# A change to a kernel

A Trainium2 kernel in Tile for eight cores. Each change is traced through the code before it is run; then its result is given, and at the end why.

## The inputs

From the reference program:

~~~python
kernel_name = 'mk_seq_preln_d2_jaxref_r8_026ea9'
~~~

The reference program's inputs, by name, type and shape, before any split over the cores:

~~~text
L0_attn_x: bfloat16 [2, 1024, 128]
L0_attn_W_Q: bfloat16 [16, 64, 128]
L0_attn_b_Q: bfloat16 [16, 64]
L0_attn_W_K: bfloat16 [16, 64, 128]
L0_attn_b_K: bfloat16 [16, 64]
L0_attn_W_V: bfloat16 [16, 64, 128]
L0_attn_b_V: bfloat16 [16, 64]
L0_attn_W_O: bfloat16 [16, 128, 64]
L0_attn_b_O: bfloat16 [128]
L0_ffn_wg_red: bfloat16 [16, 128]
L0_ffn_wg: bfloat16 [8, 16]
L0_ffn_w1: bfloat16 [8, 128, 512]
L0_ffn_b1: bfloat16 [8, 512]
L0_ffn_w2: bfloat16 [8, 512, 128]
L0_ffn_b2: bfloat16 [8, 128]
L1_attn_fc1_w: bfloat16 [128, 128]
L1_attn_fc1_b: bfloat16 [128]
L1_attn_in_proj_w: bfloat16 [512, 128]
L1_attn_conv_w: bfloat16 [256, 4]
L1_attn_conv_b: bfloat16 [256]
L1_attn_x_proj_w: bfloat16 [40, 256]
L1_attn_dt_proj_w: bfloat16 [256, 8]
L1_attn_dt_proj_b: bfloat16 [256]
L1_attn_A_log: bfloat16 [256, 16]
L1_attn_D: bfloat16 [256]
L1_attn_out_proj_w: bfloat16 [128, 256]
L1_attn_fc2_w: bfloat16 [128, 128]
L1_attn_fc2_b: bfloat16 [128]
L1_ffn_gate_w: bfloat16 [8, 128]
L1_ffn_gate_b: bfloat16 [8]
L1_ffn_rms_w: bfloat16 [8]
L1_ffn_w1: bfloat16 [8, 128, 256]
L1_ffn_b1: bfloat16 [8, 256]
L1_ffn_w2: bfloat16 [8, 256, 128]
L1_ffn_b2: bfloat16 [8, 128]
~~~

## The kernel

This version passes the check below. Parts that the changes do not touch are left out, as marked.

~~~python
import ml_dtypes
import numpy as np
import concourse.bass as bass
from concourse import mybir
BF = mybir.dt.bfloat16
F32 = mybir.dt.float32
I32 = mybir.dt.int32
AF = mybir.ActivationFunctionType
ALU = mybir.AluOpType
AX = mybir.AxisListType
ET = mybir.EngineType
G8 = [list(range(8))]
M_LIM = 6.25
C_LIM = 200.0
def input_shard_spec():
    q4 = ("core_b", "hbm")
    return {
        "L0_attn_x": ("core_a", None, None),
        "L1_attn_dt_proj_w": (q4, None),
        "L1_attn_dt_proj_b": (q4,),
        "L1_attn_A_log": (q4, None),
        "L1_attn_D": (q4,),
    }
# ... lines 24 to 27 left out
    for cc in range(64):
# ... lines 29 to 43 left out
def kernel(tc, ins, outs):
    nc = tc.nc
    V, S, P, T, SP = nc.vector, nc.scalar, nc.gpsimd, nc.tensor, nc.sync
    I = {k.replace("L0_", "a_").replace("L1_", "b_"): v[(slice(None),) * len(v.shape)] for k, v in ins.items()}
# ... lines 48 to 55 left out
    ):
        def big(name="big", dt=F32):
            return PS.tile([128, 1024], dt, tag="big", bufs=2, name=name)
        def acc(name="acc"):
            return PS.tile([128, 512], F32, tag="acc", bufs=2, name=name)
        def sm(name="sm", dt=F32):
            return PS.tile([128, 512 if dt == F32 else 1024], dt, tag="sm", bufs=2, name=name)
        def wt(shape, dt, name):
            return W.tile(shape, dt, name=name)
        ones = wt([128, 128], BF, "ones")
        V.memset(ones[:], 1.0)
        def warm(n):
            wp = sm("warm")
            for _ in range(n):
                T.matmul(wp[:].rearrange("p (a b) -> p a b", a=4), lhsT=ones[:], rhs=ones[:].unsqueeze(1).to_broadcast([128, 4, 128]), start=True, stop=True)
# ... lines 71 to 79 left out
        S.dma_start(out=wk[:], in_=I["a_attn_W_K"].rearrange("(a h) (k two) d -> (h k) a (two d)", a=4, two=2))
        S.dma_start(out=wq[:], in_=I["a_attn_W_Q"].rearrange("(a h) (k two) d -> (h k) a (two d)", a=4, two=2))
        S.dma_start(out=ident[:], in_=cst["ident"][:, :])
        S.preload_act_table_set("natural_log_exp_and_others")
        bq = wt([4, 128, 2], BF, "bq")
        P.dma_start(out=bq[:], in_=I["a_attn_b_Q"].rearrange("(a h) (k two) -> a (h k) two", a=4, two=2))
# ... lines 86 to 88 left out
        P.dma_start(out=hmask[:], in_=cst["hmask"][:, :])
# ... lines 90 to 109 left out
        b2 = wt([8, 128], BF, "b2")
# ... lines 111 to 175 left out
        eps = wt([128, 1], F32, "eps")
# ... lines 177 to 187 left out
        V.memset(e4[:, 4:5], 1.0)
        yz = wt([64, 2, 1024], BF, "yz")
        P.memset(yz[:], 0.0)
        vpid = V.partition_id()
        vb = V.snap(vpid // 4)
        tpid = T.partition_id()
        tb = T.snap(tpid // 4)
        eidx = wt([128, 8], F32, "eidx")
        for e in range(8):
            P.memset(eidx[:, e : e + 1], float(8 - e))
        def stats(src, n, name):
            st = K.tile([128, n, 6], F32, name=name + "st", tag=f"lnst{n}")
            mv = K.tile([128, n, 2], F32, name=name + "mv", tag=f"lnmv{n}", bufs=4)
            for i in range(n):
                V.bn_stats(out=st[:, i, :], in_=src[i])
            for i in range(n):
                V.bn_aggr(out=mv[:, i, :], in_=st[:, i, :])
            return mv
        def rstd_act(mv, n, name):
            rs = K.tile([128, n], F32, name=name + "rs", tag=f"lnrs{n}", bufs=4)
            S.activation(out=rs[:], in_=mv[:, :, 1], func=AF.Ln, bias=eps[:])
            S.activation(out=rs[:], in_=rs[:], func=AF.Exp, scale=-0.5)
            return rs
        def newton(v, n, name):
            y = K.tile([128, n], F32, name=name + "ny", tag=f"ny{n}")
            t = K.tile([128, n], F32, name=name + "nt", tag=f"nt{n}")
            steps = [
                lambda: V.tensor_scalar(out=y[:].bitcast(I32), in0=v.bitcast(I32), scalar1=1, scalar2=None, op0=ALU.logical_shift_right),
                lambda: V.tensor_scalar(out=y[:].bitcast(I32), in0=y[:].bitcast(I32), scalar1=-1, scalar2=0x5F3759DF, op0=ALU.mult, op1=ALU.add),
            ]
            for _ in range(2):
                steps += [
                    lambda: V.tensor_mul(t[:], y[:], y[:]),
                    lambda: V.scalar_tensor_tensor(out=t[:], in0=t[:], scalar=-0.5, in1=v, op0=ALU.mult, op1=ALU.mult),
                    lambda: V.scalar_tensor_tensor(out=y[:], in0=t[:], scalar=1.5, in1=y[:], op0=ALU.add, op1=ALU.mult),
                ]
            return y, steps
        def run(*lists):
            lists = [list(x) for x in lists]
            while any(lists):
                for x in lists:
                    if x:
                        x.pop(0)()
        def apply(dst, src, mv, rs, i):
            V.tensor_scalar(out=dst, in0=src, scalar1=mv[:, i, 0:1], scalar2=rs[:, i : i + 1], op0=ALU.subtract, op1=ALU.mult)
        xnT = [wt([128, 256], BF, f"xnT{j}") for j in range(4)]
        M = wt([128, 16, 128], BF, "M")
        cb = wt([128, 16], F32, "cb")
        def make_m():
# ... lines 237 to 245 left out
            return mps
        def evac_m(mps, a0, a1):
            for g in range(2):
                S.copy(M[:].rearrange("p (a h) d -> p h a d", h=4)[:, 2 * g : 2 * g + 2, a0:a1],
                       mps[g][:].rearrange("p (h a d) -> p h a d", h=2, a=4)[:, :, a0:a1])
        def ln1_stats(j):
            return stats([xb[j][:, i, :] for i in range(2)], 2, f"l1{j}")
        def ln1_apply(j, mv, rs, eng):
            xn = K.tile([128, 2, 128], BF, name=f"xn{j}", tag="xn", bufs=4)
            for i in range(2):
                eng.tensor_scalar(out=xn[:, i, :], in0=xb[j][:, i, :], scalar1=mv[:, i, 0:1], scalar2=rs[:, i : i + 1],
                                  op0=ALU.subtract, op1=ALU.mult)
            return xn
        def ln1_T(j, xn, eng):
            tp = sm("tp", BF)
            for i in range(2):
                T.transpose(tp[:, i * 128 : i * 128 + 128], xn[:, i, :], ident[:])
            (S.copy if eng is S else V.tensor_copy)(xnT[j][:], tp[:, 0:256])
        Yall = wt([128, 32, 128], BF, "Yall")
        def make_y(i):
            qh, hq = i // 4, i % 4
            yp = sm("yp")
            for h in range(4):
                T.matmul(yp[:, h * 128 : h * 128 + 128], lhsT=M[:, 4 * hq + h, :], rhs=xnT[0][:, qh * 128 : qh * 128 + 128], start=True, stop=True)
            V.tensor_add(Yall[:, 4 * i : 4 * i + 4, :], yp[:].rearrange("p (h q) -> p h q", h=4), cb[:, 4 * hq : 4 * hq + 4].unsqueeze(2).to_broadcast([128, 4, 128]))
        warm(5)
        mps = make_m()
# ... lines 273 to 277 left out
        bp = sm("bqp", BF)
# ... lines 279 to 284 left out
        bqb = wt([128, 2, 4, 4], BF, "bqb")
        V.tensor_tensor(out=bqb[:], in0=bqT[:].unsqueeze(3).to_broadcast([128, 2, 4, 4]), in1=hmask[:].unsqueeze(1).unsqueeze(1).to_broadcast([128, 2, 4, 4]), op=ALU.mult)
        ln1_T(0, xn1[0], V)
        cps = sm("cps")
# ... lines 289 to 292 left out
        V.tensor_copy(cb[:], cps[:, 0:16])
        make_y(0)
        warm(2)
        mv1[2] = ln1_stats(2)
        rs1[2] = rstd_act(mv1[2], 2, "l12")
        evac_m(mps, 1, 4)
        ln1_T(1, xn1[1], S)
        mv1[3] = ln1_stats(3)
        rs1[3] = rstd_act(mv1[3], 2, "l13")
        xn1[2] = ln1_apply(2, mv1[2], rs1[2], V)
        xn1[3] = ln1_apply(3, mv1[3], rs1[3], V)
        wvT = wt([128, 1024], BF, "wvT")
        def make_wvT():
            wp = sm("wvp", BF)
            for a in range(8):
                T.transpose(wp[:, a * 128 : a * 128 + 128], wv[:, a, :], ident[:])
            S.copy(wvT[:].rearrange("d (p a) -> d a p", a=8), wp[:].rearrange("d (a p) -> d a p", a=8))
        def make_v(st):
            for i in range(2):
# ... lines 312 to 322 left out
        def flag_a():
            for a in range(2):
                m = K.tile([128, 8, 128], F32, name="msq", tag="dA", bufs=4)
                P.tensor_mul(m[:], M[:, 8 * a : 8 * a + 8, :], M[:, 8 * a : 8 * a + 8, :])
                msq.append(m)
        def flag_b(a):
            V.reduce_sum(fs[:, 8 * a : 8 * a + 8], msq[a][:], axis=AX.X)
        def flag_c():
            V.tensor_scalar_mul(fs[:, 0:16], fs[:, 0:16], 1.0 / M_LIM)
            V.scalar_tensor_tensor(out=fs[:, 16:32], in0=cb[:], scalar=1.0 / C_LIM, in1=cb[:], op0=ALU.mult, op1=ALU.mult)
        def flag_d():
            fp = sm("fp")
            T.matmul(fp[0:1, 0:32], lhsT=onesf[:], rhs=fs[:], start=True, stop=True)
            fm = wt([1, 1], F32, "fm")
            V.reduce_max(fm[:], fp[0:1, 0:32], axis=AX.X)
            V.tensor_scalar(out=flg[:], in0=fm[:], scalar1=1.0, scalar2=None, op0=ALU.is_gt)
        woT = wt([128, 8, 128], BF, "woT")
        crow = wt([1, 128], BF, "crow")
# ... lines 341 to 351 left out
        def prep_crow_a():
            cp = sm("cp")
            for a in range(8):
                T.matmul(cp[:, 0:1], lhsT=woT[:, a, :], rhs=bvT[:, a : a + 1], start=(a == 0), stop=(a == 7))
            V.tensor_copy(ccol[:], cp[:, 0:1])
        def prep_crow_b():
            cp = sm("cpr")
            T.matmul(cp[0:1, 0:128], lhsT=ccol[:], rhs=ident[:], start=True, stop=False)
            T.matmul(cp[0:1, 0:128], lhsT=ones[0:1, 0:1], rhs=bo[:], start=False, stop=True)
            V.tensor_copy(crow[:], cp[0:1, 0:128])
        WgT = wt([128, 8], F32, "WgT")
        wgf = wt([8, 16], F32, "wgf")
        wgn = wt([8, 1], F32, "wgn")
        def prep_gate_a():
            V.tensor_copy(wgf[:], wg[:])
            wgsq = wt([8, 16], F32, "wgsq")
            V.tensor_mul(wgsq[:], wgf[:], wgf[:])
            V.reduce_sum(wgn[:], wgsq[:], axis=AX.X)
            V.tensor_scalar_max(wgn[:], wgn[:], 1e-8)
        def prep_gate_s():
            S.activation(out=wgn[:], in_=wgn[:], func=AF.Ln)
            S.activation(out=wgn[:], in_=wgn[:], func=AF.Exp, scale=-0.5)
        wgrf = wt([16, 128], F32, "wgrf")
        wguT = wt([16, 8], F32, "wguT")
        def prep_gate_b():
            V.tensor_scalar_mul(wgf[:], wgf[:], wgn[:])
            V.tensor_copy(wgrf[:], wgr[:])
        def prep_gate_c():
            gp = sm("gp")
            T.transpose(gp[0:16, 0:8], wgf[:], identf[0:8, 0:8])
            V.tensor_copy(wguT[:], gp[0:16, 0:8])
        def prep_gate_d():
            gp = sm("gp2")
            T.matmul(gp[:, 0:8], lhsT=wgrf[:], rhs=wguT[:], start=True, stop=True)
            V.tensor_copy(WgT[:], gp[:, 0:8])
# ... lines 387 to 394 left out
        def prep_conv_a():
            P.tensor_copy(f1b5[:, 0:4], fc1b[:].to_broadcast([128, 4]))
            mp = sm("inpT", BF)
            for ct in range(2):
                T.transpose(mp[:, ct * 128 : ct * 128 + 128], inpx[:, ct, :], ident[:])
            T.transpose(mp[:, 256:320], inpz[:], ident[0:64, 0:64])
            V.tensor_copy(inpT[:], mp[:, 0:256])
            V.tensor_copy(zT[:], mp[:, 256:320])
        def prep_conv_b():
            mp = sm("WxTp")
            T.matmul(mp[:, 0:256], lhsT=fc1[:], rhs=inpT[:], start=True, stop=True)
# ... lines 406 to 414 left out
        def prep_conv_d():
            mp = sm("bLp")
            T.matmul(mp[0:5, 0:256], lhsT=f1b5[:], rhs=inpT[:], start=True, stop=False)
            T.matmul(mp[0:5, 0:256], lhsT=e4[:], rhs=convb[:], start=False, stop=True)
            V.tensor_mul(biasL[:, 64:320], mp[0:5, 0:256], cw5[:])
            V.tensor_mul(biasL[:, 0:64], mp[0:5, 192:256], cw5[:, 192:256])
        def prep_conv_e():
            mp = sm("bTp")
            for n in range(2):
                for ct in range(2):
                    c0 = (64 if n == 0 else 0) + ct * 128
                    T.matmul(mp[:, 2 * n + ct : 2 * n + ct + 1], lhsT=biasL[0:5, c0 : c0 + 128], rhs=ineg[:, 3:4], start=True, stop=True)
            V.tensor_copy(biasT[:], mp[:, 0:4])
        xpTs = wt([128, 4, 40], BF, "xpTs")
        Bl = wt([128, 4, 8, 16], BF, "Bl")
        Cl = wt([128, 4, 8, 16], BF, "Cl")
        WdT = wt([128, 4, 64], BF, "WdT")
        def vcol(v):
            return (64 if v < 2 else 0) + (v % 2) * 128
# ... lines 434 to 445 left out
        def prep_dt():
            mp = sm("dtp")
            for v in range(4):
                T.matmul(mp[:, v * 64 : v * 64 + 64], lhsT=xpw[0:8, vcol(v) : vcol(v) + 128], rhs=dtwT[:], start=True, stop=True)
            V.tensor_copy(WdT[:].rearrange("p a b -> p (a b)"), mp[:, 0:256])
# ... lines 451 to 479 left out
        def prep_out_b():
            mp = sm("wofp")
            for j in range(4):
                T.matmul(mp[0:64, j * 128 : j * 128 + 128], lhsT=outp[:, j * 64 : j * 64 + 64], rhs=fc2T[:], start=True, stop=True)
            S.copy(Wof[:].rearrange("p a d -> p (a d)"), mp[0:64, :])
        Ob = [wt([128, 4, 64], BF, f"Ob{i}") for i in range(8)]
        OT = wt([128, 8, 256], BF, "OT")
        x1 = wt([128, 2, 128], F32, "x1")
# ... lines 488 to 490 left out
        gm = [wt([128, 8], F32, f"gm{i}") for i in range(2)]
        gsub = [wt([128, 8], F32, f"gsub{i}") for i in range(2)]
        score = [wt([128, 1], F32, f"score{i}") for i in range(2)]
        gmT = [wt([8, 128], BF, f"gmT{i}") for i in range(2)]
        def norm_quad(i, op, width=4):
            rc = K.tile([128, 4, 1], F32, name="rc", tag="rc")
            ov = op[:, 0:260].rearrange("p (h k) -> p h k", h=4)
            V.reciprocal(rc[:], ov[:, :, 64:65])
            V.tensor_mul(Ob[i][:], ov[:, :, 0:64], rc[:].to_broadcast([128, 4, 64]))
        def ot_quad(i):
            qh, hq = i // 4, i % 4
            tp = sm("otp", BF)
            for a in range(2):
                T.transpose(tp[:, a * 128 : a * 128 + 128], Ob[i][:, 2 * a : 2 * a + 2, :].rearrange("p h k -> p (h k)"), ident[:])
            V.tensor_copy(OT[:, 2 * hq : 2 * hq + 2, qh * 128 : qh * 128 + 128], tp[:, 0:256].rearrange("p (a q) -> p a q", a=2))
        def chain_a(qh):
            ap_ = sm("ap_")
            for hp in range(8):
                T.matmul(ap_[:, 0:128], lhsT=OT[:, hp, qh * 128 : qh * 128 + 128], rhs=woT[:, hp, :], start=(hp == 0), stop=False)
            T.matmul(ap_[:, 0:128], lhsT=ones[0:1, :], rhs=crow[:], start=False, stop=True)
            V.tensor_add(x1[:, qh, :], ap_[:, 0:128], xb[0][:, qh, :])
            return stats([x1[:, qh, :]], 1, f"l2{qh}")
        def chain_b(qh, mv, fast, beside=()):
            if fast:
                rs = rstd_act(mv, 1, f"l2{qh}")
            else:
                ve = K.tile([128, 1], F32, name="ve", tag="ve")
                rs, steps = newton(ve[:], 1, f"l2{qh}")
                run([lambda: V.tensor_scalar_add(ve[:], mv[:, :, 1], 1e-5)] + steps, beside)
            xn2 = K.tile([128, 128], F32, name="xn2", tag="xn2")
            apply(xn2[:], x1[:, qh, :], mv, rs, 0)
            return xn2
        def chain_c(qh, xn2):
            tp = sm("x2T")
            T.transpose(tp[:, 0:128], xn2[:], identf[:])
            V.tensor_copy(x2Tb[qh][:], tp[:, 0:128])
            V.tensor_copy(x2Tf[qh][:], tp[:, 0:128])
        def chain_d(qh):
            gp = sm("glog")
            T.matmul(gp[:, 0:8], lhsT=x2Tf[qh][:], rhs=WgT[:], start=True, stop=True)
            lm = K.tile([128, 1], F32, name="lm", tag="lm")
            V.reduce_max(lm[:], gp[:, 0:8], axis=AX.X)
            eq = K.tile([128, 8], F32, name="eq", tag="eq")
            V.scalar_tensor_tensor(out=eq[:], in0=gp[:, 0:8], scalar=lm[:], in1=eidx[:], op0=ALU.is_equal, op1=ALU.mult)
            V.tensor_scalar(out=gsub[qh][:], in0=gp[:, 0:8], scalar1=lm[:], scalar2=None, op0=ALU.subtract)
            first = K.tile([128, 1], F32, name="first", tag="first")
            V.reduce_max(first[:], eq[:], axis=AX.X)
            V.tensor_scalar(out=gm[qh][:], in0=eq[:], scalar1=first[:], scalar2=None, op0=ALU.is_equal)
            return None
        def chain_e(qh, fast):
            if fast:
                S.activation(out=gsub[qh][:], in_=gsub[qh][:], func=AF.Exp)
                V.reduce_sum(score[qh][:], gsub[qh][:], axis=AX.X)
            else:
                S.activation(out=gsub[qh][:], in_=gsub[qh][:], func=AF.Tanh, scale=0.5)
                V.tensor_scalar(out=gsub[qh][:], in0=gsub[qh][:], scalar1=-1.0, scalar2=1.0, op0=ALU.mult, op1=ALU.add)
                V.reciprocal(gsub[qh][:], gsub[qh][:])
                V.reduce_sum(score[qh][:], gsub[qh][:], axis=AX.X)
                V.tensor_scalar(out=score[qh][:], in0=score[qh][:], scalar1=2.0, scalar2=-8.0, op0=ALU.mult, op1=ALU.add)
            V.reciprocal(score[qh][:], score[qh][:])
            V.tensor_scalar_mul(gm[qh][:], gm[qh][:], score[qh][:])
        def chain_f(qh):
            gp = sm("gmT")
            T.transpose(gp[0:8, 0:128], gm[qh][:], identf[:])
            V.tensor_copy(gmT[qh][:], gp[0:8, 0:128])
        ops = {}
        def qk(it):
            sc = big("sc")
            for i in range(2):
                T.matmul(sc[:, i * 512 : i * 512 + 512], lhsT=xnT[it % 4][:, i * 128 : i * 128 + 128],
                         rhs=Yall[:, it // 4 * 4 : it // 4 * 4 + 4, :].rearrange("p h q -> p (h q)"), start=True, stop=True)
            return sc
# ... lines 563 to 575 left out
        st_ = {}
        misc = {
# ... lines 578 to 586 left out
            12: [lambda: prep_wo(1), prep_gate_b],
            13: [lambda: make_y(4), lambda: ot_quad(1)],
            14: [prep_gate_c, lambda: flag_b(0), prep_crow_a],
            15: [prep_crow_b],
            16: [prep_gate_d, lambda: ot_quad(2)],
            17: [lambda: make_y(5), lambda: flag_b(1)],
            18: [flag_c],
            19: [lambda: ot_quad(3), prep_A],
            20: [lambda: st_.update(mv=chain_a(0))],
            21: [lambda: make_y(6), lambda: st_.update(xn2=chain_b(0, st_["mv"], True))],
            22: [lambda: ot_quad(4), flag_d],
            23: [lambda: chain_c(0, st_["xn2"])],
            24: [lambda: make_y(7), prep_conv_a],
            25: [lambda: chain_d(0)],
            26: [lambda: chain_e(0, True), prep_conv_b],
            27: [lambda: ot_quad(5), lambda: chain_f(0)],
            28: [prep_conv_d],
            29: [prep_xp],
# ... lines 605 to 609 left out
        for it in range(32):
            E = K.tile([128, 2, 512], BF, name="E", tag="row", bufs=13)
# ... lines 612 to 623 left out
        def slow_attention():
            with tc.For_i(0, 16) as i:
                op = acc("sop")
                for h in range(2):
                    ss = big("ss")
                    for j in range(4):
                        T.matmul(ss[:, j * 256 : j * 256 + 256], lhsT=Yall[:, bass.ds(2 * i + h, 1), :].rearrange("p o q -> p (o q)"), rhs=xnT[j][:],
                                 start=True, stop=True)
                    nm = K.tile([128, 1], F32, name="nm", tag="nm")
                    V.reduce_max(nm[:], ss[:], axis=AX.X)
                    V.tensor_scalar_mul(nm[:], nm[:], -0.125)
                    Eq = K.tile([128, 1024], BF, name="Eq", tag="row", bufs=13)
                    S.activation(out=Eq[:], in_=ss[:], func=AF.Exp, scale=0.125, bias=nm[:])
                    tp = sm("etp", BF)
                    for st in range(8):
                        T.transpose(tp[:, st * 128 : st * 128 + 128], Eq[:, st * 128 : st * 128 + 128], ident[:])
                    Et = K.tile([128, 8, 128], BF, name="Et", tag="row", bufs=13)
                    V.tensor_copy(Et[:].rearrange("p a b -> p (a b)"), tp[:])
                    for st in range(8):
                        T.matmul(op[:, h * 65 : h * 65 + 65], lhsT=Et[:, st, :], rhs=vaug[:, st, bass.ds((i % 8) * 2 + h, 1), :].rearrange("p o k -> p (o k)"),
                                 start=(h == 0 and st == 0), stop=(st == 7), skip_group_check=True)
                rc = K.tile([128, 2, 1], F32, name="src", tag="src")
                ov = op[:, 0:130].rearrange("p (h k) -> p h k", h=2)
                V.reciprocal(rc[:], ov[:, :, 64:65])
                so = K.tile([128, 2, 64], BF, name="so", tag="so")
                V.tensor_mul(so[:], ov[:, :, 0:64], rc[:].to_broadcast([128, 2, 64]))
                tp = sm("sotp", BF)
                T.transpose(tp[:, 0:128], so[:].rearrange("p h k -> p (h k)"), ident[:])
                V.tensor_copy(OT[:].rearrange("p a q -> p (a q)")[:, bass.ds((i % 8) * 256 + (i // 8) * 128, 128)], tp[:, 0:128])
            tp = sm("obp", BF)
            for a in range(2):
                T.transpose(tp[:, a * 128 : a * 128 + 128], OT[:, 6 + a, 128:256], ident[:])
            V.tensor_copy(Ob[7][:].rearrange("p h k -> p (h k)"), tp[:, 0:256])
            mv = chain_a(0)
            chain_c(0, chain_b(0, mv, True))
            chain_d(0)
            chain_e(0, True)
            chain_f(0)
        with tc.If(rv > 0, preferred_fallthrough_block=False):
            slow_attention()
        S.preload_act_table_set("gelu_and_others")
        hTs = {}
        accs = [[wt([128, 128], F32, f"moe{i}{o}") for o in range(2)] for i in range(2)]
        def moe_mm1(s):
            qh, ep = s // 4, s % 4
            hps = big("hps")
            for o in range(2):
                T.matmul(hps[:, o * 512 : o * 512 + 512], lhsT=b1r[64 * o : 64 * o + 4, ep, :], rhs=blk[64 * o : 64 * o + 4, :], start=True, stop=True,
                         tile_position=(64 * o, 0))
            for o in range(2):
                for t in range(4):
                    c = o * 512 + t * 128
                    T.matmul(hps[:, c : c + 128], lhsT=w1[ep][:, o, t * 128 : t * 128 + 128], rhs=x2Tb[qh][:], start=False, stop=True,
                             skip_group_check=True)
            hT = K.tile([128, 1024], BF, name="hT", tag="row", bufs=13)
            S.activation(out=hT[:], in_=hps[:], func=AF.Gelu)
            hTs[s] = hT
        def moe_mm2(s):
            qh, ep = s // 4, s % 4
            yp = acc("yp0")
            if ep == 0:
                T.matmul(yp[:, 256:384], lhsT=gmT[qh][:], rhs=b2[:], start=True, stop=True)
            for o in range(2):
                for t in range(4):
                    T.matmul(yp[:, o * 128 : o * 128 + 128], lhsT=hTs[s][:, o * 512 + t * 128 : o * 512 + t * 128 + 128],
                             rhs=w2[ep][:, o * 4 + t, :], start=(t == 0), stop=(t == 3))
            def stt(o):
                V.scalar_tensor_tensor(out=accs[qh][o][:], in0=yp[:, o * 128 : o * 128 + 128], scalar=gm[qh][:, 2 * ep + o : 2 * ep + o + 1],
                                       in1=accs[qh][o][:], op0=ALU.mult, op1=ALU.add)
            a0, a1 = accs[qh]
            if ep == 0:
                return [lambda: V.tensor_add(a0[:], yp[:, 256:384], x1[:, qh, :]),
                        lambda: V.tensor_scalar_mul(a1[:], yp[:, 128:256], gm[qh][:, 1:2]), lambda: stt(0)]
            if ep == 3:
                return [lambda: stt(0),
                        lambda: V.scalar_tensor_tensor(out=x2[:, qh, :], in0=yp[:, 128:256], scalar=gm[qh][:, 7:8], in1=a0[:], op0=ALU.mult, op1=ALU.add)]
            return [lambda: stt(0), lambda: stt(1)] + ([lambda: V.tensor_add(a0[:], a0[:], a1[:])] if ep == 2 else [])
        x3T = [wt([128, 128], BF, f"x3T{i}") for i in range(2)]
        ev = wt([128, 8, 256], BF, "ev")
        def ln3(qh, fast, beside=()):
            mv = stats([x2[:, qh, :]], 1, f"l3{qh}")
            if fast:
                rs = rstd_act(mv, 1, f"l3{qh}")
            else:
                ve = K.tile([128, 1], F32, name="ve3", tag="ve")
                rs, steps = newton(ve[:], 1, f"l3{qh}")
                run([lambda: V.tensor_scalar_add(ve[:], mv[:, :, 1], 1e-5)] + steps, beside)
            xn3 = K.tile([128, 128], BF, name="xn3", tag="xn3")
            apply(xn3[:], x2[:, qh, :], mv, rs, 0)
            return xn3
        def ln3_t(qh, xn3):
            tp = sm("x3T", BF)
            T.transpose(tp[:, 0:128], xn3[:], ident[:])
            V.tensor_copy(x3T[qh][:], tp[:, 0:128])
        moe_mm1(0)
        ot_quad(7)
        moe_mm1(1)
        mv = chain_a(1)
        warm(2)
        s0 = moe_mm2(0)
        moe_mm1(2)
        s1 = moe_mm2(1)
        xn2 = chain_b(1, mv, False, s0 + s1)
        moe_mm1(3)
        chain_c(1, xn2)
        run(moe_mm2(2))
        chain_d(1)
        moe_mm1(4)
        chain_e(1, False)
        run(moe_mm2(3))
        moe_mm1(5)
        chain_f(1)
        s0 = moe_mm2(4)
        moe_mm1(6)
        s1 = moe_mm2(5)
        xn3 = ln3(0, False, s0 + s1)
        moe_mm1(7)
        S.preload_act_table_set("natural_log_exp_and_others")
        ln3_t(0, xn3)
        run(moe_mm2(6))
        run(moe_mm2(7))
        xn3 = ln3(1, True)
        S.preload_act_table_set("silu_and_others")
        warm(4)
        ln3_t(1, xn3)
        with tc.collective(replica_groups=G8, shared_outs=[ev[:]], sems=2) as cc:
            for qh in range(2):
# ... lines 751 to 754 left out
        prep_out_b()
        warm(4)
        xs = ev[:].rearrange("p r f -> p (r f)")
        u = wt([128, 2, 2, 512], BF, "u")
# ... lines 759 to 762 left out
        def seq(t0, cnt):
            return xs[:, bass.ds(tb * 1024 + t0, cnt)]
        def conv(n, ct, o):
            c0 = vcol(2 * n + ct)
            for w in (3, 2, 1, 0):
# ... lines 768 to 777 left out
        for m in range(2):
            S.activation(out=zs[64 * m : 64 * m + 64, :], in_=zp[0:64, m * 512 : m * 512 + 512], func=AF.Silu, bias=bz[0:64, :])
        conv(1, 0, acc("up10"))
        conv(1, 1, big("up11"))
        S.preload_act_table_set("natural_log_exp_and_others")
        for ct in range(2):
            for n in range(2):
                T.matmul(dp[64 * n : 64 * n + 64, :], lhsT=WdT[:, 2 * n + ct, :], rhs=u[:, n, ct, :], start=False, stop=(ct == 1), skip_group_check=True)
        sp1 = wt([128, 512], F32, "sp1")
        S.activation(out=sp1[:], in_=dp[:], func=AF.Exp)
        S.activation(out=sp1[:], in_=sp1[:], func=AF.Ln, bias=1.0)
        dt = wt([128, 512], BF, "dt")
        V.scalar_tensor_tensor(out=dt[:], in0=dp[:], scalar=88.0, in1=sp1[:], op0=ALU.max, op1=ALU.min)
        du = wt([128, 512], BF, "du")
        for n in range(2):
            r = slice(64 * n, 64 * n + 64)
            V.tensor_mul(du[r, :], dt[r, :], u[r, n, 0, :])
        Bb = wt([128, 1024], BF, "Bb")
        Cb = wt([128, 1024], BF, "Cb")
        def bc(dst, lw):
            bp = big("bp")
            for n in range(2):
                for ct in range(2):
                    T.matmul(bp[:, n * 512 : n * 512 + 512], lhsT=lw[:, 2 * n + ct].rearrange("p a b -> p (a b)"), rhs=u[:, n, ct, :],
                             start=(ct == 0), stop=(ct == 1))
            S.copy(dst[:], bp[:])
        def dta(k):
            ap2 = big("dA")
            for n in range(2):
                r = slice(64 * n, 64 * n + 64)
                T.matmul(ap2[:, n * 512 : n * 512 + 512], lhsT=Asel[r, k, :], rhs=dt[r, :], start=True, stop=True)
            dA = K.tile([128, 1024], F32, name="dA", tag="dA", bufs=4)
            S.activation(out=dA[:], in_=ap2[:], func=AF.Exp)
            return dA
        def dbu(k):
            dup = big("dup")
            for n in range(2):
                r = slice(64 * n, 64 * n + 64)
                T.matmul(dup[:, n * 512 : n * 512 + 512], lhsT=sel[r, k, :], rhs=du[r, :], start=True, stop=True)
            dBu = K.tile([128, 1024], BF, name="dBu", tag="row", bufs=13)
            if k == 0:
                V.tensor_mul(dBu[:], dup[:], Bb[:])
            else:
                dus = K.tile([128, 1024], BF, name="dus", tag="row", bufs=13)
                S.copy(dus[:], dup[:])
                P.tensor_mul(dBu[:], dus[:], Bb[:])
            return dBu
        bc(Bb, Bl)
        ya = acc("ya")
        dA, dB = {}, {}
        def prepare(k):
            dA[k] = dta(k)
            dB[k] = dbu(k)
        prepare(0)
        for n in range(2):
            r = slice(64 * n, 64 * n + 64)
            T.matmul(ya[r, :], lhsT=diagD[r, :], rhs=u[r, n, 0, :], start=True, stop=False, skip_group_check=True)
        prepare(1)
        bc(Cb, Cl)
        prepare(2)
        def reduce_k(k, hc):
            for n in range(2):
                T.matmul(ya[64 * n : 64 * n + 64, :], lhsT=red[:, k, :], rhs=hc[:, n * 512 : n * 512 + 512], start=False, stop=(k == 7),
                         skip_group_check=True)
        pend = []
        for k in range(8):
            hs = K.tile([128, 1024], BF, name="hs", tag="row", bufs=13)
            V.tensor_tensor_scan(out=hs[:], data0=dA[k][:], data1=dB[k][:], initial=0.0, op0=ALU.mult, op1=ALU.add)
            if k + 3 < 8:
                prepare(k + 3)
            hc = K.tile([128, 1024], BF, name="hc", tag="row", bufs=13)
# ... lines 849 to 859 left out
            (recv,) = cc.sems
            inc = cc.remote_dma_broadcast_einops(ey[:], yz[:].rearrange("p b (s f) -> p (b s) f", s=4), remote_sem=recv, rearrange="R p S f -> S p R f")
            cc.wait_inc(recv, inc, acquire=[ey[:]])
        warm(8)
        x3 = wt([128, 2, 128], F32, "x3")
        x4T = [wt([128, 128], BF, f"x4T{i}") for i in range(2)]
        mvs, rss = [], []
        for i in range(2):
            mp = sm("mo")
            T.matmul(mp[:, 0:128], lhsT=ones[0:1, :], rhs=fc2b[:], start=True, stop=False)
            for r in range(4):
                T.matmul(mp[:, 0:128], lhsT=ey[:, bass.ds(tb * 4 + r, 1), i * 128 : i * 128 + 128].rearrange("p o f -> p (o f)"), rhs=Wof[:, r, :],
                         start=False, stop=(r == 3))
            V.tensor_add(x3[:, i, :], mp[:, 0:128], x2[:, i, :])
            mvs.append(stats([x3[:, i, :]], 1, f"l4{i}"))
            rss.append(rstd_act(mvs[i], 1, f"l4{i}"))
        S.preload_act_table_set("gelu_and_others")
        def ffn_bias(a):
            hps = big("hps1")
            for o in range(2):
                T.matmul(hps[:, o * 512 : o * 512 + 512], lhsT=c1r[64 * o : 64 * o + 4, a, :], rhs=blk[64 * o : 64 * o + 4, :], start=True, stop=True,
                         tile_position=(64 * o, 0))
            return hps
        def ffn_mm1(i, a, hps):
            for o in range(2):
                for j in range(4):
                    k = a * 8 + o * 4 + j
                    c = o * 512 + j * 128
                    T.matmul(hps[:, c : c + 128], lhsT=v1w[:, k // 2, (k % 2) * 128 : (k % 2) * 128 + 128], rhs=x4T[i][:], start=False, stop=True,
                             skip_group_check=True)
            hT = K.tile([128, 1024], BF, name="hT1", tag="row", bufs=13)
            S.activation(out=hT[:], in_=hps[:], func=AF.Gelu)
            return hT
# ... lines 893 to 901 left out
        gp = sm("g1")
        for i in range(2):
            o = gp[:, i * 8 : i * 8 + 8]
            T.matmul(o, lhsT=x4T[i][:], rhs=gwT[:], start=True, stop=False)
            T.matmul(o, lhsT=ones[0:1, :], rhs=gb[:], start=False, stop=True)
        h0.append(ffn_mm1(0, 1, hp0[1]))
        l1 = wt([128, 2, 8], F32, "l1")
        V.tensor_copy(l1[:].rearrange("p a e -> p (a e)"), gp[:, 0:16])
        sq = wt([128, 2, 8], F32, "sq")
        V.tensor_mul(sq[:], l1[:], l1[:])
        V.tensor_mul(l1[:], l1[:], rwb[:].to_broadcast([128, 2, 8]))
        ms = wt([128, 2], F32, "ms")
        V.reduce_sum(ms[:], sq[:], axis=AX.X)
        lm1 = wt([128, 2], F32, "lm1")
        V.reduce_max(lm1[:], l1[:], axis=AX.X)
        V.tensor_scalar(out=ms[:], in0=ms[:], scalar1=0.125, scalar2=float(np.finfo(np.float32).eps), op0=ALU.mult, op1=ALU.add)
        rm, steps = newton(ms[:], 2, "rms")
        run(steps)
        for i in range(2):
            V.tensor_scalar(out=l1[:, i, :], in0=l1[:, i, :], scalar1=lm1[:, i : i + 1], scalar2=rm[:, i : i + 1], op0=ALU.subtract, op1=ALU.mult)
        th1 = wt([128, 2, 8], F32, "th1")
        ng = wt([128, 2], F32, "ng")
        def gate1():
            S.activation(out=th1[:], in_=l1[:], func=AF.Tanh)
            V.tensor_scalar(out=th1[:], in0=th1[:], scalar1=-1.0, scalar2=1.0, op0=ALU.mult, op1=ALU.add)
            V.reciprocal(th1[:], th1[:])
            V.reduce_sum(ng[:], th1[:], axis=AX.X)
            V.tensor_scalar(out=ng[:], in0=ng[:], scalar1=2e-6, scalar2=1.0 - 8e-6, op0=ALU.mult, op1=ALU.add)
            V.reciprocal(ng[:], ng[:])
        eo = [wt([128, 8, 128], BF, f"eo{i}") for i in range(2)]
        xo = [wt([128, 128], BF, f"xo{i}") for i in range(2)]
        def ffn_out(yp, hT, a):
            if a == 0:
                T.matmul(yp[:, 0:128], lhsT=ones[0:1, :], rhs=c2s[:], start=True, stop=False)
            for k in range(8 * a, 8 * a + 8):
                T.matmul(yp[:, 0:128], lhsT=hT[:, (k % 8) * 128 : (k % 8) * 128 + 128], rhs=v2w[:, k, :], start=False, stop=(k == 15))
        def fin(i, yp):
            V.scalar_tensor_tensor(out=xo[i][:], in0=yp[:, 0:128], scalar=ng[:, i : i + 1], in1=x3[:, i, :], op0=ALU.mult, op1=ALU.add)
        h1 = [ffn_mm1(1, 0, ffn_bias(0))]
        gate1()
        y0 = acc("yp1")
        ffn_out(y0, h0[0], 0)
        ffn_out(y0, h0[1], 1)
        h1.append(ffn_mm1(1, 1, ffn_bias(1)))
        fin(0, y0)
        y1 = acc("yp1")
        ffn_out(y1, h1[0], 0)
        ffn_out(y1, h1[1], 1)
        fin(1, y1)
        with tc.collective(replica_groups=G8, shared_outs=[eo[0][:], eo[1][:]], sems=2) as cc:
# ... lines 952 to 958 left out
~~~

## The check

Each version is built for the chip and then run in the instruction-level simulator with its race detector on. The run must end, and the outputs must be finite and agree with the reference within bounds. A version can fail by a data race, a semaphore race, a deadlock, NaN or inf, wrong values, a read of memory that it has not written, or a refusal by the build. The simulator fills memory that was never written with NaN and refuses most reads of bytes that still belong to an earlier tile. Tile gives a tile its slot at its first write; tiles of one tag take their slots in the order in which the code first writes them, while other ready work may be reordered; a deadlock over slots is found when the kernel is built.

## Change 1, to the kernel above

~~~diff
--- before.py
+++ after.py
@@ -188,6 +188,9 @@
         V.memset(e4[:, 4:5], 1.0)
         yz = wt([64, 2, 1024], BF, "yz")
         P.memset(yz[:], 0.0)
+        ebase = wt([128, 2, 8], F32, "ebase")
+        P.memset(ebase[:, 0, :], float(np.e))
+        P.memset(ebase[:, 1, :], float(np.exp(2.0 * np.sqrt(8.0))))
         vpid = V.partition_id()
         vb = V.snap(vpid // 4)
         tpid = T.partition_id()
@@ -208,20 +211,10 @@
             S.activation(out=rs[:], in_=mv[:, :, 1], func=AF.Ln, bias=eps[:])
             S.activation(out=rs[:], in_=rs[:], func=AF.Exp, scale=-0.5)
             return rs
-        def newton(v, n, name):
-            y = K.tile([128, n], F32, name=name + "ny", tag=f"ny{n}")
-            t = K.tile([128, n], F32, name=name + "nt", tag=f"nt{n}")
-            steps = [
-                lambda: V.tensor_scalar(out=y[:].bitcast(I32), in0=v.bitcast(I32), scalar1=1, scalar2=None, op0=ALU.logical_shift_right),
-                lambda: V.tensor_scalar(out=y[:].bitcast(I32), in0=y[:].bitcast(I32), scalar1=-1, scalar2=0x5F3759DF, op0=ALU.mult, op1=ALU.add),
-            ]
-            for _ in range(2):
-                steps += [
-                    lambda: V.tensor_mul(t[:], y[:], y[:]),
-                    lambda: V.scalar_tensor_tensor(out=t[:], in0=t[:], scalar=-0.5, in1=v, op0=ALU.mult, op1=ALU.mult),
-                    lambda: V.scalar_tensor_tensor(out=y[:], in0=t[:], scalar=1.5, in1=y[:], op0=ALU.add, op1=ALU.mult),
-                ]
-            return y, steps
+        def rstd(v, n, name, e=1e-5):
+            rs = K.tile([128, n], F32, name=name + "rp", tag=f"lnrp{n}", bufs=4)
+            P.tensor_scalar(out=rs[:], in0=v, scalar1=e, scalar2=-0.5, op0=ALU.add, op1=ALU.pow)
+            return rs
         def run(*lists):
             lists = [list(x) for x in lists]
             while any(lists):
@@ -294,8 +287,8 @@
         make_y(0)
         warm(2)
         mv1[2] = ln1_stats(2)
+        evac_m(mps, 1, 4)
         rs1[2] = rstd_act(mv1[2], 2, "l12")
-        evac_m(mps, 1, 4)
         ln1_T(1, xn1[1], S)
         mv1[3] = ln1_stats(3)
         rs1[3] = rstd_act(mv1[3], 2, "l13")
@@ -367,10 +360,8 @@
             wgsq = wt([8, 16], F32, "wgsq")
             V.tensor_mul(wgsq[:], wgf[:], wgf[:])
             V.reduce_sum(wgn[:], wgsq[:], axis=AX.X)
-            V.tensor_scalar_max(wgn[:], wgn[:], 1e-8)
         def prep_gate_s():
-            S.activation(out=wgn[:], in_=wgn[:], func=AF.Ln)
-            S.activation(out=wgn[:], in_=wgn[:], func=AF.Exp, scale=-0.5)
+            P.tensor_scalar(out=wgn[:], in0=wgn[:], scalar1=1e-8, scalar2=-0.5, op0=ALU.max, op1=ALU.pow)
         wgrf = wt([16, 128], F32, "wgrf")
         wguT = wt([16, 8], F32, "wguT")
         def prep_gate_b():
@@ -503,20 +494,20 @@
             for a in range(2):
                 T.transpose(tp[:, a * 128 : a * 128 + 128], Ob[i][:, 2 * a : 2 * a + 2, :].rearrange("p h k -> p (h k)"), ident[:])
             V.tensor_copy(OT[:, 2 * hq : 2 * hq + 2, qh * 128 : qh * 128 + 128], tp[:, 0:256].rearrange("p (a q) -> p a q", a=2))
-        def chain_a(qh):
+        def chain_a0(qh):
             ap_ = sm("ap_")
-            for hp in range(8):
-                T.matmul(ap_[:, 0:128], lhsT=OT[:, hp, qh * 128 : qh * 128 + 128], rhs=woT[:, hp, :], start=(hp == 0), stop=False)
-            T.matmul(ap_[:, 0:128], lhsT=ones[0:1, :], rhs=crow[:], start=False, stop=True)
+            T.matmul(ap_[:, 0:128], lhsT=ones[0:1, :], rhs=crow[:], start=True, stop=False)
+            for hp in range(6):
+                T.matmul(ap_[:, 0:128], lhsT=OT[:, hp, qh * 128 : qh * 128 + 128], rhs=woT[:, hp, :], start=False, stop=False)
+            return ap_
+        def chain_a(qh, ap_=None):
+            ap_ = ap_ or chain_a0(qh)
+            for hp in range(6, 8):
+                T.matmul(ap_[:, 0:128], lhsT=OT[:, hp, qh * 128 : qh * 128 + 128], rhs=woT[:, hp, :], start=False, stop=(hp == 7))
             V.tensor_add(x1[:, qh, :], ap_[:, 0:128], xb[0][:, qh, :])
             return stats([x1[:, qh, :]], 1, f"l2{qh}")
-        def chain_b(qh, mv, fast, beside=()):
-            if fast:
-                rs = rstd_act(mv, 1, f"l2{qh}")
-            else:
-                ve = K.tile([128, 1], F32, name="ve", tag="ve")
-                rs, steps = newton(ve[:], 1, f"l2{qh}")
-                run([lambda: V.tensor_scalar_add(ve[:], mv[:, :, 1], 1e-5)] + steps, beside)
+        def chain_b(qh, mv):
+            rs = rstd(mv[:, :, 1], 1, f"l2{qh}")
             xn2 = K.tile([128, 128], F32, name="xn2", tag="xn2")
             apply(xn2[:], x1[:, qh, :], mv, rs, 0)
             return xn2
@@ -530,23 +521,15 @@
             T.matmul(gp[:, 0:8], lhsT=x2Tf[qh][:], rhs=WgT[:], start=True, stop=True)
             lm = K.tile([128, 1], F32, name="lm", tag="lm")
             V.reduce_max(lm[:], gp[:, 0:8], axis=AX.X)
+            V.tensor_scalar(out=gsub[qh][:], in0=gp[:, 0:8], scalar1=lm[:], scalar2=None, op0=ALU.subtract)
+            P.tensor_tensor(out=gsub[qh][:], in0=ebase[:, 0, :], in1=gsub[qh][:], op=ALU.pow)
             eq = K.tile([128, 8], F32, name="eq", tag="eq")
             V.scalar_tensor_tensor(out=eq[:], in0=gp[:, 0:8], scalar=lm[:], in1=eidx[:], op0=ALU.is_equal, op1=ALU.mult)
-            V.tensor_scalar(out=gsub[qh][:], in0=gp[:, 0:8], scalar1=lm[:], scalar2=None, op0=ALU.subtract)
             first = K.tile([128, 1], F32, name="first", tag="first")
             V.reduce_max(first[:], eq[:], axis=AX.X)
             V.tensor_scalar(out=gm[qh][:], in0=eq[:], scalar1=first[:], scalar2=None, op0=ALU.is_equal)
-            return None
-        def chain_e(qh, fast):
-            if fast:
-                S.activation(out=gsub[qh][:], in_=gsub[qh][:], func=AF.Exp)
-                V.reduce_sum(score[qh][:], gsub[qh][:], axis=AX.X)
-            else:
-                S.activation(out=gsub[qh][:], in_=gsub[qh][:], func=AF.Tanh, scale=0.5)
-                V.tensor_scalar(out=gsub[qh][:], in0=gsub[qh][:], scalar1=-1.0, scalar2=1.0, op0=ALU.mult, op1=ALU.add)
-                V.reciprocal(gsub[qh][:], gsub[qh][:])
-                V.reduce_sum(score[qh][:], gsub[qh][:], axis=AX.X)
-                V.tensor_scalar(out=score[qh][:], in0=score[qh][:], scalar1=2.0, scalar2=-8.0, op0=ALU.mult, op1=ALU.add)
+        def chain_e(qh):
+            V.reduce_sum(score[qh][:], gsub[qh][:], axis=AX.X)
             V.reciprocal(score[qh][:], score[qh][:])
             V.tensor_scalar_mul(gm[qh][:], gm[qh][:], score[qh][:])
         def chain_f(qh):
@@ -593,12 +576,12 @@
             18: [flag_c],
             19: [lambda: ot_quad(3), prep_A],
             20: [lambda: st_.update(mv=chain_a(0))],
-            21: [lambda: make_y(6), lambda: st_.update(xn2=chain_b(0, st_["mv"], True))],
+            21: [lambda: make_y(6), lambda: st_.update(xn2=chain_b(0, st_["mv"]))],
             22: [lambda: ot_quad(4), flag_d],
             23: [lambda: chain_c(0, st_["xn2"])],
             24: [lambda: make_y(7), prep_conv_a],
             25: [lambda: chain_d(0)],
-            26: [lambda: chain_e(0, True), prep_conv_b],
+            26: [lambda: chain_e(0), prep_conv_b],
             27: [lambda: ot_quad(5), lambda: chain_f(0)],
             28: [prep_conv_d],
             29: [prep_xp],
@@ -655,21 +638,25 @@
                 T.transpose(tp[:, a * 128 : a * 128 + 128], OT[:, 6 + a, 128:256], ident[:])
             V.tensor_copy(Ob[7][:].rearrange("p h k -> p (h k)"), tp[:, 0:256])
             mv = chain_a(0)
-            chain_c(0, chain_b(0, mv, True))
+            chain_c(0, chain_b(0, mv))
             chain_d(0)
-            chain_e(0, True)
+            chain_e(0)
             chain_f(0)
         with tc.If(rv > 0, preferred_fallthrough_block=False):
             slow_attention()
         S.preload_act_table_set("gelu_and_others")
         hTs = {}
         accs = [[wt([128, 128], F32, f"moe{i}{o}") for o in range(2)] for i in range(2)]
-        def moe_mm1(s):
-            qh, ep = s // 4, s % 4
+        def moe_bias(s):
+            ep = s % 4
             hps = big("hps")
             for o in range(2):
                 T.matmul(hps[:, o * 512 : o * 512 + 512], lhsT=b1r[64 * o : 64 * o + 4, ep, :], rhs=blk[64 * o : 64 * o + 4, :], start=True, stop=True,
                          tile_position=(64 * o, 0))
+            return hps
+        def moe_mm1(s, hps=None):
+            qh, ep = s // 4, s % 4
+            hps = hps or moe_bias(s)
             for o in range(2):
                 for t in range(4):
                     c = o * 512 + t * 128
@@ -681,33 +668,29 @@
         def moe_mm2(s):
             qh, ep = s // 4, s % 4
             yp = acc("yp0")
-            if ep == 0:
-                T.matmul(yp[:, 256:384], lhsT=gmT[qh][:], rhs=b2[:], start=True, stop=True)
             for o in range(2):
                 for t in range(4):
                     T.matmul(yp[:, o * 128 : o * 128 + 128], lhsT=hTs[s][:, o * 512 + t * 128 : o * 512 + t * 128 + 128],
                              rhs=w2[ep][:, o * 4 + t, :], start=(t == 0), stop=(t == 3))
-            def stt(o):
+            if ep == 2:
+                T.matmul(yp[:, 256:384], lhsT=gmT[qh][:], rhs=b2[:], start=True, stop=True)
+            def stt(o, first=None):
                 V.scalar_tensor_tensor(out=accs[qh][o][:], in0=yp[:, o * 128 : o * 128 + 128], scalar=gm[qh][:, 2 * ep + o : 2 * ep + o + 1],
-                                       in1=accs[qh][o][:], op0=ALU.mult, op1=ALU.add)
+                                       in1=first if first is not None else accs[qh][o][:], op0=ALU.mult, op1=ALU.add)
             a0, a1 = accs[qh]
             if ep == 0:
-                return [lambda: V.tensor_add(a0[:], yp[:, 256:384], x1[:, qh, :]),
-                        lambda: V.tensor_scalar_mul(a1[:], yp[:, 128:256], gm[qh][:, 1:2]), lambda: stt(0)]
+                return [lambda: stt(0, x1[:, qh, :]), lambda: V.tensor_scalar_mul(a1[:], yp[:, 128:256], gm[qh][:, 1:2])]
             if ep == 3:
                 return [lambda: stt(0),
                         lambda: V.scalar_tensor_tensor(out=x2[:, qh, :], in0=yp[:, 128:256], scalar=gm[qh][:, 7:8], in1=a0[:], op0=ALU.mult, op1=ALU.add)]
-            return [lambda: stt(0), lambda: stt(1)] + ([lambda: V.tensor_add(a0[:], a0[:], a1[:])] if ep == 2 else [])
+            if ep == 2:
+                return [lambda: stt(0), lambda: stt(1), lambda: V.tensor_add(a1[:], a1[:], yp[:, 256:384]), lambda: V.tensor_add(a0[:], a0[:], a1[:])]
+            return [lambda: stt(0), lambda: stt(1)]
         x3T = [wt([128, 128], BF, f"x3T{i}") for i in range(2)]
         ev = wt([128, 8, 256], BF, "ev")
-        def ln3(qh, fast, beside=()):
+        def ln3(qh):
             mv = stats([x2[:, qh, :]], 1, f"l3{qh}")
-            if fast:
-                rs = rstd_act(mv, 1, f"l3{qh}")
-            else:
-                ve = K.tile([128, 1], F32, name="ve3", tag="ve")
-                rs, steps = newton(ve[:], 1, f"l3{qh}")
-                run([lambda: V.tensor_scalar_add(ve[:], mv[:, :, 1], 1e-5)] + steps, beside)
+            rs = rstd(mv[:, :, 1], 1, f"l3{qh}")
             xn3 = K.tile([128, 128], BF, name="xn3", tag="xn3")
             apply(xn3[:], x2[:, qh, :], mv, rs, 0)
             return xn3
@@ -715,35 +698,35 @@
             tp = sm("x3T", BF)
             T.transpose(tp[:, 0:128], xn3[:], ident[:])
             V.tensor_copy(x3T[qh][:], tp[:, 0:128])
-        moe_mm1(0)
+        hp = moe_bias(0)
+        ap_ = chain_a0(1)
         ot_quad(7)
+        moe_mm1(0, hp)
+        mv = chain_a(1, ap_)
         moe_mm1(1)
-        mv = chain_a(1)
-        warm(2)
-        s0 = moe_mm2(0)
+        xn2 = chain_b(1, mv)
+        run(moe_mm2(0))
         moe_mm1(2)
-        s1 = moe_mm2(1)
-        xn2 = chain_b(1, mv, False, s0 + s1)
+        chain_c(1, xn2)
+        run(moe_mm2(1))
         moe_mm1(3)
-        chain_c(1, xn2)
-        run(moe_mm2(2))
         chain_d(1)
         moe_mm1(4)
-        chain_e(1, False)
+        run(moe_mm2(2))
+        chain_e(1)
+        moe_mm1(5)
         run(moe_mm2(3))
-        moe_mm1(5)
         chain_f(1)
-        s0 = moe_mm2(4)
+        run(moe_mm2(4))
+        xn3 = ln3(0)
         moe_mm1(6)
-        s1 = moe_mm2(5)
-        xn3 = ln3(0, False, s0 + s1)
+        run(moe_mm2(5))
+        ln3_t(0, xn3)
         moe_mm1(7)
-        S.preload_act_table_set("natural_log_exp_and_others")
-        ln3_t(0, xn3)
+        S.preload_act_table_set("silu_and_others")
         run(moe_mm2(6))
         run(moe_mm2(7))
-        xn3 = ln3(1, True)
-        S.preload_act_table_set("silu_and_others")
+        xn3 = ln3(1)
         warm(4)
         ln3_t(1, xn3)
         with tc.collective(replica_groups=G8, shared_outs=[ev[:]], sems=2) as cc:
@@ -783,6 +766,16 @@
         for ct in range(2):
             for n in range(2):
                 T.matmul(dp[64 * n : 64 * n + 64, :], lhsT=WdT[:, 2 * n + ct, :], rhs=u[:, n, ct, :], start=False, stop=(ct == 1), skip_group_check=True)
+        Bb = wt([128, 1024], BF, "Bb")
+        Cb = wt([128, 1024], BF, "Cb")
+        def bc(dst, lw):
+            bp = big("bp")
+            for n in range(2):
+                for ct in range(2):
+                    T.matmul(bp[:, n * 512 : n * 512 + 512], lhsT=lw[:, 2 * n + ct].rearrange("p a b -> p (a b)"), rhs=u[:, n, ct, :],
+                             start=(ct == 0), stop=(ct == 1))
+            (V.tensor_copy if lw is Bl else S.copy)(dst[:], bp[:])
+        bc(Bb, Bl)
         sp1 = wt([128, 512], F32, "sp1")
         S.activation(out=sp1[:], in_=dp[:], func=AF.Exp)
         S.activation(out=sp1[:], in_=sp1[:], func=AF.Ln, bias=1.0)
@@ -792,15 +785,6 @@
         for n in range(2):
             r = slice(64 * n, 64 * n + 64)
             V.tensor_mul(du[r, :], dt[r, :], u[r, n, 0, :])
-        Bb = wt([128, 1024], BF, "Bb")
-        Cb = wt([128, 1024], BF, "Cb")
-        def bc(dst, lw):
-            bp = big("bp")
-            for n in range(2):
-                for ct in range(2):
-                    T.matmul(bp[:, n * 512 : n * 512 + 512], lhsT=lw[:, 2 * n + ct].rearrange("p a b -> p (a b)"), rhs=u[:, n, ct, :],
-                             start=(ct == 0), stop=(ct == 1))
-            S.copy(dst[:], bp[:])
         def dta(k):
             ap2 = big("dA")
             for n in range(2):
@@ -822,18 +806,19 @@
                 S.copy(dus[:], dup[:])
                 P.tensor_mul(dBu[:], dus[:], Bb[:])
             return dBu
-        bc(Bb, Bl)
         ya = acc("ya")
         dA, dB = {}, {}
         def prepare(k):
             dA[k] = dta(k)
             dB[k] = dbu(k)
-        prepare(0)
+        dB[0] = dbu(0)
+        dA[0] = dta(0)
+        dB[1] = dbu(1)
+        dA[1] = dta(1)
+        bc(Cb, Cl)
         for n in range(2):
             r = slice(64 * n, 64 * n + 64)
             T.matmul(ya[r, :], lhsT=diagD[r, :], rhs=u[r, n, 0, :], start=True, stop=False, skip_group_check=True)
-        prepare(1)
-        bc(Cb, Cl)
         prepare(2)
         def reduce_k(k, hc):
             for n in range(2):
@@ -860,6 +845,7 @@
             (recv,) = cc.sems
             inc = cc.remote_dma_broadcast_einops(ey[:], yz[:].rearrange("p b (s f) -> p (b s) f", s=4), remote_sem=recv, rearrange="R p S f -> S p R f")
             cc.wait_inc(recv, inc, acquire=[ey[:]])
+        S.preload_act_table_set("gelu_and_others")
         warm(8)
         x3 = wt([128, 2, 128], F32, "x3")
         x4T = [wt([128, 128], BF, f"x4T{i}") for i in range(2)]
@@ -872,8 +858,7 @@
                          start=False, stop=(r == 3))
             V.tensor_add(x3[:, i, :], mp[:, 0:128], x2[:, i, :])
             mvs.append(stats([x3[:, i, :]], 1, f"l4{i}"))
-            rss.append(rstd_act(mvs[i], 1, f"l4{i}"))
-        S.preload_act_table_set("gelu_and_others")
+            rss.append(rstd(mvs[i][:, :, 1], 1, f"l4{i}"))
         def ffn_bias(a):
             hps = big("hps1")
             for o in range(2):
@@ -914,20 +899,15 @@
         V.reduce_sum(ms[:], sq[:], axis=AX.X)
         lm1 = wt([128, 2], F32, "lm1")
         V.reduce_max(lm1[:], l1[:], axis=AX.X)
-        V.tensor_scalar(out=ms[:], in0=ms[:], scalar1=0.125, scalar2=float(np.finfo(np.float32).eps), op0=ALU.mult, op1=ALU.add)
-        rm, steps = newton(ms[:], 2, "rms")
-        run(steps)
+        rm = rstd(ms[:], 2, "rms", e=8.0 * float(np.finfo(np.float32).eps))
         for i in range(2):
             V.tensor_scalar(out=l1[:, i, :], in0=l1[:, i, :], scalar1=lm1[:, i : i + 1], scalar2=rm[:, i : i + 1], op0=ALU.subtract, op1=ALU.mult)
         th1 = wt([128, 2, 8], F32, "th1")
         ng = wt([128, 2], F32, "ng")
-        def gate1():
-            S.activation(out=th1[:], in_=l1[:], func=AF.Tanh)
-            V.tensor_scalar(out=th1[:], in0=th1[:], scalar1=-1.0, scalar2=1.0, op0=ALU.mult, op1=ALU.add)
-            V.reciprocal(th1[:], th1[:])
-            V.reduce_sum(ng[:], th1[:], axis=AX.X)
-            V.tensor_scalar(out=ng[:], in0=ng[:], scalar1=2e-6, scalar2=1.0 - 8e-6, op0=ALU.mult, op1=ALU.add)
-            V.reciprocal(ng[:], ng[:])
+        P.tensor_tensor(out=th1[:], in0=ebase[:, 1:2, :].to_broadcast([128, 2, 8]), in1=l1[:], op=ALU.pow)
+        V.reduce_sum(ng[:], th1[:], axis=AX.X)
+        V.tensor_scalar(out=ng[:], in0=ng[:], scalar1=1e-6, scalar2=1.0, op0=ALU.mult, op1=ALU.add)
+        V.reciprocal(ng[:], ng[:])
         eo = [wt([128, 8, 128], BF, f"eo{i}") for i in range(2)]
         xo = [wt([128, 128], BF, f"xo{i}") for i in range(2)]
         def ffn_out(yp, hT, a):
@@ -938,11 +918,10 @@
         def fin(i, yp):
             V.scalar_tensor_tensor(out=xo[i][:], in0=yp[:, 0:128], scalar=ng[:, i : i + 1], in1=x3[:, i, :], op0=ALU.mult, op1=ALU.add)
         h1 = [ffn_mm1(1, 0, ffn_bias(0))]
-        gate1()
         y0 = acc("yp1")
         ffn_out(y0, h0[0], 0)
+        h1.append(ffn_mm1(1, 1, ffn_bias(1)))
         ffn_out(y0, h0[1], 1)
-        h1.append(ffn_mm1(1, 1, ffn_bias(1)))
         fin(0, y0)
         y1 = acc("yp1")
         ffn_out(y1, h1[0], 0)
~~~

### Trace

1. The hunks, in order.
   - `ebase` [128,2,8] F32 is added, with two Pool memsets.
   - `newton` is removed; `rstd` (Pool add, then pow, tag `lnrp{n}`, bufs=4) replaces it.
   - `evac_m(mps, 1, 4)` moves above `rstd_act(mv1[2]…)`.
   - `prep_gate_s` becomes one Pool max-then-pow on `wgn`.
   - `chain_a` is split: `chain_a0` does `crow` first and then hp 0..5; `chain_a` does hp 6,7.
   - `chain_b`, `chain_d`, `chain_e` and `ln3` lose their fast/slow forms.
   - `moe_bias` is split from `moe_mm1`. `moe_mm2` moves the `b2` matmul from ep 0 to ep 2.
   - The MoE schedule is reordered and `warm(2)` dropped.
   - `bc(Bb, Bl)` moves before softplus and copies on Vector; `dbu`/`dta` are reordered for k=0,1.
   - The gelu preload moves up; the final LN, RMS and gate use pow; the last `ffn_mm1` moves up.

2. `ebase`: is each byte written before it is read? `P.memset(ebase[:, 0, :], …)` and `[:, 1, :]` fill all 16 columns on 128 partitions, before any chain. The pool grows by 64 bytes per partition, which is small. Both uses are on Pool, and each element stays on its own partition, so the warning that Q7 cores are not ordered against each other has no cross-core read to bite on.

3. Pool operands. `P.tensor_scalar(out=rs[:], in0=v, …)` takes `mv[:, :, 1]` or `ms[:]`, all SBUF F32. `wgn` and `gsub` are SBUF too, and so are `l1` and `th1`. Pool cannot access PSUM; `gp[:, 0:8]` is still read only by Vector, which first writes `gsub`. No PSUM operand reaches Pool. Whether pow is accepted on Pool the Trainium skill does not say; this is a residual risk.

4. Arithmetic of LN and `wgn`. The form (v+1e-5)^-0.5 equals the Newton target. max(s,1e-8)^-0.5 equals exp(-0.5 ln max(s,1e-8)); the removed Vector max is folded into the Pool op. The bases are positive, so no NaN arises.

5. First gate. The old slow form: 1/(1-tanh(x/2)) = (1+e^x)/2; eight terms summed, times 2, minus 8, gives sum e^x. The new form raises `ebase[:, 0, :]`=e to x, and x≤0 after subtracting `lm`. The sums are equal. `chain_d` writes `gsub` on Vector, Pool rewrites it in place, `chain_e` reduces it on Vector; Tile orders these accesses to one tile.

6. RMS gate: do the constants agree? The new `rm` = (S+8eps)^-0.5 = (S/8+eps)^-0.5/√8, so `l1` is smaller by √8. Base exp(2√8) raised to it gives e^{2x}. The old path: the sum of 1/(1-tanh x) = 4 + ½Σe^{2x}; times 2e-6 plus 1-8e-6 gives 1 + 1e-6Σe^{2x}. The new line is `scalar1=1e-6, scalar2=1.0`. It agrees exactly. The broadcast `ebase[:, 1:2, :].to_broadcast([128, 2, 8])` matches `l1`'s shape.

7. `chain_a0(1)` runs before `ot_quad(7)`. Does it read OT columns not yet written? It reads hp 0..5 at qh=1. `ot_quad(i)` writes `2*hq : 2*hq+2`: i=4 gives 0,1; i=5 gives 2,3; i=6 gives 4,5; i=7 gives 6,7. Quads 4 and 5 are printed at iterations 22 and 27; quad 6's entry is in left-out lines, but the old code calls only `ot_quad(7)` before a sum over all eight, so quad 6 is issued earlier. hp 6,7 are read in `chain_a(1, ap_)` after `ot_quad(7)`.

8. PSUM group of `ap_`. `crow` has start=True, the middle ones start=False, hp=7 stop=True. Between the two parts, `ot_quad(7)` transposes into the other `sm` slot, another bank, and `moe_mm1(0, hp)` writes a `big` slot. No second start lands in `ap_`'s bank, so its written-bits survive. `crow` comes from iteration 15, before iteration 20.

9. Slots. `sm` has two: `ap_` holds one, `otp` the other; `otp` is freed by its Vector copy, and `ap_` needs only that copy to finish. No cycle. `big`: `hps` 0 is first written by `moe_bias(0)`, hps 1 takes the second slot, hps 2 waits for Gelu of 0, which needs only `x2Tb[0]`. hps 4 needs `x2Tb[1]` from `chain_c(1)`, called before `moe_mm1(3)`, and that chain needs no `big` slot.

10. MoE order by hand. s=0: `stt(0, x1)` sets a0 = x1 + y0·g0; a1 = y1·g1. s=1: both add. s=2: both add, a1 += bias, a0 += a1. s=3: stt(0), then `x2` = y·g7 + a0. All eight experts, bias and residual are present once. s=4 needs `gm[1]` from `chain_e(1)`, called earlier; s=6 needs `gmT[1]` from `chain_f(1)`, before s=4. `ln3(0)` reads `x2[:, 0]` written by s=3, run before it.

11. Does the late `b2` matmul with start=True damage columns 0:256? By the Trainium skill's PSUM page start clears bits of the bank, not data; the two expert groups have ended, so their sums stay. Vector reads against the TensorE write in that bank are serialised by Tile's bank tracking.

12. Pool inside the `If`. Before, the printed `slow_attention` issued only on TensorE, Vector and Scalar; now `chain_b` and `chain_d` put pow on Pool within `tc.If(rv > 0…)`. Does Pool hold `rv`? Its load is in left-out lines. The body already holds `tc.For_i(0, 16)`, whose back edge is an all-engine barrier, so Pool had to take that branch already. This supports the access without proving which engines load `rv`.

13. Scan part. `bc(Bb, Bl)` needs `u`, complete since the preceding `dp` matmuls read all four blocks. Its `bp` waits on earlier `big` tiles, which convolution and Silu consumers free. Vector copies PSUM to SBUF, legal. `dbu(0)` reads `Bb` after it. Order: dup0, dA0, dup1, dA1, bp, dup2, dA2, each with its own consumer already traced. `ya` starts both partition halves before any `reduce_k`. Four `dA` slots hold k=0,1,2 and then k=3, as needed.

14. Tables and tail. After the second exchange only Gelu remains among the printed transcendental calls; Ln, Exp and Tanh are gone there. `h1` still appends index 1 before `ffn_out(y1, h1[1], 1)`; `y0`'s `acc` bank is not touched by the interleaved `big` matmuls. `gate1` is inlined, and `ng` is ready before `fin`. The bodies of prep_wo, conv, prep_xp and others are partly left out and not guessed at.

15. Weighing. No fault is established. The algebra of both gates closes, each moved read has an earlier writer, and the slots have no cycle. The open points are pow's legality on Pool, Pool in the `If`, and the truth value of a tile in `ap_ or chain_a0(qh)`. The riskiest new access is `chain_a0(1)` reading OT before quad 7; `for hp in range(6)` closes it. A pass is forecast, with a build refusal as the next possibility.

Verdict before the run: it passes the check (chance of passing: 80 in 100).

### Result

The version was refused by the build.

~~~text
AssertionError: tensor_scalar on nc.gpsimd: op0=max and op1=pow must each be one of bypass, add, subtract, mult, max, min, is_equal, is_gt, is_ge, is_le, is_lt, the Pool engine's TENSOR_SCALAR op set (neuron-cc: NCC_IXCG966 "Instruction engine check failed (Pool)"; a bit-vector op pair is a Vector-engine-only form there, NCC_IBIR766). not_equal and the bit-vector ops run on nc.vector.tensor_scalar; divide, pow, mod and abs_max on neither engine's tensor_scalar
~~~

## Trying a fix

The build refuses a `tensor_scalar` on Pool with op0=max and op1=pow. That pair occurs only in the new line of `prep_gate_s`, `P.tensor_scalar(out=wgn[:], ..., op0=ALU.max, op1=ALU.pow)`. The message lists the accepted ops: max is among them, pow is not, and pow is ruled out for Vector's `tensor_scalar` too. Steps 3 and 15 left pow's legality open. The new `rstd` has the same slip with add and pow; it was not reached because its first printed call is at iteration 21. A repair has to supply the power -0.5 without a scalar op. The change already computes both gates with `P.tensor_tensor(..., op=ALU.pow)`, a form the message does not name. So add or max stays alone in `tensor_scalar`, and a tile of -0.5 gives the exponent. Moving the line to Vector would be refused as well.

~~~diff
--- before.py
+++ after.py
@@ -192,4 +192,6 @@
         P.memset(ebase[:, 0, :], float(np.e))
         P.memset(ebase[:, 1, :], float(np.exp(2.0 * np.sqrt(8.0))))
+        nhalf = wt([128, 2], F32, "nhalf")
+        P.memset(nhalf[:], -0.5)
         vpid = V.partition_id()
         vb = V.snap(vpid // 4)
@@ -214,5 +216,6 @@
         def rstd(v, n, name, e=1e-5):
             rs = K.tile([128, n], F32, name=name + "rp", tag=f"lnrp{n}", bufs=4)
-            P.tensor_scalar(out=rs[:], in0=v, scalar1=e, scalar2=-0.5, op0=ALU.add, op1=ALU.pow)
+            P.tensor_scalar(out=rs[:], in0=v, scalar1=e, scalar2=None, op0=ALU.add)
+            P.tensor_tensor(out=rs[:], in0=rs[:], in1=nhalf[:, 0:n], op=ALU.pow)
             return rs
         def run(*lists):
@@ -362,5 +365,6 @@
             V.reduce_sum(wgn[:], wgsq[:], axis=AX.X)
         def prep_gate_s():
-            P.tensor_scalar(out=wgn[:], in0=wgn[:], scalar1=1e-8, scalar2=-0.5, op0=ALU.max, op1=ALU.pow)
+            P.tensor_scalar(out=wgn[:], in0=wgn[:], scalar1=1e-8, scalar2=None, op0=ALU.max)
+            P.tensor_tensor(out=wgn[:], in0=wgn[:], in1=nhalf[0:8, 0:1], op=ALU.pow)
         wgrf = wt([16, 128], F32, "wgrf")
         wguT = wt([16, 8], F32, "wguT")
~~~

No Pool `tensor_scalar` in the printed lines carries pow any more. `nhalf` costs 8 bytes per partition before padding, is written before every use, and `0:n` fits n of 1 and 2. Each base is positive and each element stays in its partition. The main risk is that pow is refused in `tensor_tensor` too, where the gates would fail as well. Pool work inside the `If` and the reordered slots have not yet been run. A pass is more likely than not. Chance of passing: 70 in 100.

The patched version passed the check.

The pass confirms that Pool's `tensor_tensor` takes pow and that the build accepts the split; the patched version was not run on a chip. The patch cures the fault for the check. No run tested its hunks alone, and none shows that the `If` branch was taken. The message names the pair of max and pow, so the line of `prep_gate_s` was refused before any call of `rstd` was built; the call of `prep_gate_s` itself stands in left-out lines. It gives up the single instruction per inverse root; the add and max could also stand on Vector.

## Why change 1 failed

An operator's legality depends on the instruction form and the engine, and the build holds a fixed op set for `tensor_scalar` on Pool; the set comes from the message. Before the change, `newton` built the inverse root from shift, multiply and add on Vector, and `prep_gate_s` used Ln and Exp on Scalar, so no printed line asked for a power operator.

On a chip. The build refuses this version, so no program exists and nothing reaches a chip.

The trace in hindsight. Step 3 met the deciding question, whether Pool accepts pow, and left it as a residual risk. Memory and dtype of the operands were settled; legality of the operator was left open and then outweighed in step 15.

Step 3 also treated pow as one question. The code shows two instruction forms: `P.tensor_scalar` with `op1=ALU.pow` in `rstd` and `prep_gate_s`, and `P.tensor_tensor` with `op=ALU.pow` in `chain_d` and the last gate. The patched version keeps the second form and passes, so the forms had to be judged apart.

The printed passing kernel could have raised the weight: no printed line there uses `ALU.pow`. That is a hint, not proof. Step 4's algebra is right but says nothing about whether the instruction exists.

Two smaller slips did not affect the result. Step 1 says that `chain_d` loses a fast/slow form, but `chain_d(qh)` never had one; there the change reorders lines, adds the Pool pow and drops `return None`. Step 13 lists dup2 before dA2, but `prepare(2)` calls `dta(k)` before `dbu(k)`, so dA2 comes first.

To carry over. When a change moves arithmetic to another engine, check each ALU operator against the set allowed for that exact instruction on that engine: here pow is refused in `tensor_scalar` and accepted in Pool's `tensor_tensor`.
